# A change to a kernel

A Trainium2 kernel in raw Bass. Each change is traced through the code before it is run; then its result is given, and at the end why.

## The inputs

From the reference program:

~~~python
kernel_name = 'mk_vit_tower_d4_tok_img256_r4_af22b4'
~~~

The reference program's inputs, by name, type and shape:

~~~text
x: float32 [64, 1, 224, 224]
L0_tok_W: float32 [7, 64]
L0_tok_b: float32 [64]
L0_attn_w1: float32 [64, 64]
L0_attn_w2: float32 [64, 64]
L0_attn_w3: float32 [64, 64]
L0_attn_b3: float32 [64]
L0_attn_w0: float32 [64]
L0_ffn_Wr: float32 [64, 8]
L0_ffn_br: float32 [8]
L0_ffn_W1: float32 [8, 64, 128]
L0_ffn_b1: float32 [8, 128]
L0_ffn_W2: float32 [8, 128, 64]
L0_ffn_b2: float32 [8, 64]
L0_ffn_gamma: float32 [64]
L0_ffn_beta: float32 [64]
L1_attn_Wq: float32 [64, 64]
L1_attn_Wk: float32 [64, 64]
L1_attn_Wv: float32 [64, 64]
L1_ffn_router_w: float32 [8, 64]
L1_ffn_w1: float32 [8, 64, 64]
L1_ffn_b1: float32 [8, 64]
L1_ffn_w2: float32 [8, 64, 64]
L1_ffn_b2: float32 [8, 64]
L2_attn_time_w: float32 [512]
L2_attn_time_mix_k: float32 [1, 1, 64]
L2_attn_time_mix_v: float32 [1, 1, 64]
L2_attn_time_mix_r: float32 [1, 1, 64]
L2_attn_Wk: float32 [64, 64]
L2_attn_Wv: float32 [64, 64]
L2_attn_Wr: float32 [64, 64]
L2_attn_Wo: float32 [64, 64]
L2_ffn_Wr: float32 [64, 8]
L2_ffn_br: float32 [8]
L2_ffn_ln_g: float32 [8, 64]
L2_ffn_ln_b: float32 [8, 64]
L2_ffn_W1: float32 [8, 64, 256]
L2_ffn_b1: float32 [8, 256]
L2_ffn_W2: float32 [8, 256, 64]
L2_ffn_b2: float32 [8, 64]
L3_attn_Q: float32 [8, 64, 64]
L3_attn_E: float32 [8, 64, 64]
L3_ffn_gate_w: float32 [64, 16]
L3_ffn_gate_b: float32 [16]
L3_ffn_w1: float32 [16, 64, 128]
L3_ffn_b1: float32 [16, 128]
L3_ffn_w2: float32 [16, 128, 64]
L3_ffn_b2: float32 [16, 64]
L3_ffn_gamma: float32 [64]
L3_ffn_beta: float32 [64]
~~~

## The kernel

This version passes the check below. Parts that the changes do not touch are left out, as marked.

~~~python
import numpy as np
import concourse.bass as bass
from concourse import mybir
from contextlib import ExitStack
F32 = mybir.dt.float32
F32R = mybir.dt.float32r
BF16 = mybir.dt.bfloat16
ALU = mybir.AluOpType
ACT = mybir.ActivationFunctionType
AX = mybir.AxisListType
P = 128
NI = 64
NT = 64
D = 64
NJ = NI * NT // P
NQ = 4
QJ = NJ // NQ
HJ = NJ // 2
NG = 8
EPS = 1e-5
BIG_NEG = -3.0e38
def build(nc, a, out):
    ctx = ExitStack()
    with ctx:
        def sb(name, shape, dt=F32):
            return ctx.enter_context(nc.sbuf_tensor(name, shape, dt))
        def sem(name):
            return ctx.enter_context(nc.semaphore(name))
        H = sb("H", [P, NJ, D])
        XA = sb("XA", [P, NJ, D])
        LNB = sb("LNB", [P, 2 * NJ, D])
        XC = LNB[:, 0:NJ, :]
        SQ = LNB[:, NJ:2 * NJ, :]
        XT = sb("XT", [P, NI * NT])
        XTR = sb("XTR", [P, NI * NT], F32R)
        BIG = sb("BIG", [P, 16384])
        LNS = sb("LNS", [P, 4, NJ])
        HALFPOW = sb("HALFPOW", [P, QJ])
        RT = BIG[:, 12288:16384].rearrange("p (i j e) -> p i j e", i=8, j=NJ)
        RV = sb("RV", [P, 12, NJ])
        PS = ctx.enter_context(nc.psum_tensor("PS", [P, 8, 512], F32))
# ... lines 42 to 52 left out
        WORK = sb("WORK", [P, 2048])
        w["tokW"] = WORK[0:32, :].rearrange("p (o n) -> p o n", o=4)
        W1S = sb("W1S", [P, 2048])
        WH = sb("WH", [P, 2048], F32R)
        WL = sb("WL", [P, 2048], F32R)
        scratch = nc.dram_tensor("h_scratch", (NI, NT, D), F32, kind="Internal").ap()
# ... lines 59 to 63 left out
        class Chain:
            def __init__(self, name):
                self.s, self.n = sem(name), 0
            def link(self, eng, ins):
                self.n += 1
                ins.then_inc(self.s, 1)
                eng.wait_ge(self.s, self.n)
        dve_chain, pool_chain = Chain("dve_step"), Chain("pool_step")
        lns = {x: sem(f"ln_{x}") for x in ("sum", "mean", "centred", "squared", "var", "rstd", "out")}
        def ln_wait(eng, n, what, quarters):
            eng.wait_ge(lns[what], NQ * n + quarters)
        def q3(t, q):
            return t[:, q * QJ:(q + 1) * QJ, :]
        def bc_j(t, q):
            return t[:, q * QJ:(q + 1) * QJ].unsqueeze(2).broadcast_to([P, QJ, D])
# ... lines 79 to 102 left out
        def ln_act(s, n, behind=lambda q: None):
            for step in range(NQ + 2):
                if step < NQ:
                    ln_wait(s, n, "centred", step + 1)
                    nc.scalar.activation(q3(SQ, step), q3(XC, step), ACT.Square).then_inc(lns["squared"], 1)
                if 0 <= step - 2 < NQ:
                    behind(step - 2)
        def ln_pool(p, n):
            for q in range(NQ):
                ln_wait(p, n, "var", q + 1)
                r = LNS[:, 3, q * QJ:(q + 1) * QJ]
                pool_chain.link(p, nc.gpsimd.tensor_scalar(r, LNS[:, 2, q * QJ:(q + 1) * QJ], 1.0 / D, EPS, ALU.mult, ALU.add))
                nc.gpsimd.tensor_tensor(r, r, HALFPOW[:, 0:QJ], ALU.pow).then_inc(lns["rstd"], 1)
        UI = 8
        UN = NI // UI
        IMG = BIG[:, 0:4 * UI * 448].rearrange("p (u i c w) -> p u i c w", u=4, i=UI, c=2)
        YS = XT[:, 0:896].rearrange("p (u i w) -> p u i w", u=2, i=2)
        YTS = XT[0:112, 1024:2048].rearrange("p (u i c m) -> p u i c m", u=2, i=2, c=2)
        ZS = XT[0:32, 2048:4096].rearrange("p (b m) -> p b m", b=NI)
# ... lines 122 to 126 left out
        def tok_sp(sp):
            x = a["x"].rearrange("b o (p c) w -> p b (o c) w", c=2)
            for u in range(UN):
                if u >= 4:
                    sp.wait_ge(s_rows, u - 3)
                sp.dma_start(IMG[0:112, u % 4], x[:, u * UI:(u + 1) * UI]).then_inc(s_img[u % 4], 16)
# ... lines 133 to 173 left out
        def tok_act(s):
            for u in range(UN):
                s.wait_ge(s_rows, u + 1)
                if u >= 2:
                    s.wait_ge(s_yt, u - 1)
                nc.scalar.copy(YS[:, u % 2], PS[:, u % 2, 0:448].rearrange("p (i w) -> p i w", i=2)).then_inc(s_ys, 1)
        def tok_dve(v):
            def maps(u):
                v.wait_ge(s_z, u + 1)
                src = PS[0:32, 4 + u % 2, 0:256].rearrange("p (i g m) -> p i g m", i=2, g=4)
                dst = ZS[:, u * UI:(u + 1) * UI, :].rearrange("p (g i) m -> p i g m", i=2)
                nc.vector.tensor_copy(dst, src).then_inc(s_zs, 1)
# ... lines 186 to 195 left out
            for r in range(4):
                v.wait_ge(s_feat, r + 1)
                nc.vector.tensor_tensor(q3(H, r), PS[:, r, :].rearrange("p (s e) -> p s e", s=8),
                                        w["tokb"][:, :].unsqueeze(1).broadcast_to([P, 8, D]), ALU.add).then_inc(s_h0, 1)
        NP = NJ
        XCT = BIG[:, 12288:16384].rearrange("p (k m) -> p k m", k=NP)
        U = XT[:, 0:2048].rearrange("p (k i) -> p k i", k=NP)
        QC = XT[:, 2048:4096].rearrange("p (k i) -> p k i", k=NP)
        GATE = BIG[:, :].rearrange("p (u t i) -> p u t i", u=4, t=NI)
        MASK = SQ
        SS = XC
        ST = BIG[:, 0:2048].rearrange("p (k t) -> p k t", k=NP)
        W0S = sb("W0S", [P, 2, 32])
        s_tc, s_tcc = sem("cumulated"), sem("cumulated_copied")
        s_uq, s_uqc = sem("projected"), sem("projected_copied")
        s_preA, s_preB = sem("preact_first"), sem("preact_second")
        s_gate, s_w0 = sem("gates_done"), sem("score_weights_staged")
        s_score = sem("pair_scored")
        s_mask, s_ss = sem("mask_ready"), sem("scores_masked")
        s_st, s_stc = sem("scores_transposed"), sem("scores_t_copied")
        s_att, s_h1 = sem("attended"), sem("attended_in_h")
        s_h1st, s_h1ld = sem("h_stored"), [sem(f"h_loaded_{i}") for i in range(2)]
        def a0_pe(pe):
            for k in range(NP):
                hh, q = k // 16, k // 4
                if k % 4 == 0:
                    ln_wait(pe, 0, "out", q % 4 + 1)
                if k % 4 == 0 and q >= 4:
                    pe.wait_ge(s_tcc, q - 3)
                ins = nc.tensor.matmul(PS[:, 4 + q % 4, (k % 4) * 128:(k % 4) * 128 + 128],
                                       XA[64 * hh:64 * hh + 64, 2 * (k % 16):2 * (k % 16) + 2, :],
                                       w["IU"][64 * hh:64 * hh + 64, :], start=True, stop=True)
                if k % 4 == 3:
                    ins.then_inc(s_tc, 1)
            for i, q in enumerate(PROJ_ORDER):
                pe.wait_ge(s_tcc, 2 * q + 2)
                pe.wait_ge(s_h0, 4)
                xi = XCT[:, 8 * q:8 * q + 8, 0:64]
                xc = XCT[:, 8 * q:8 * q + 8, 64:128]
                if i >= 2:
                    pe.wait_ge(s_uqc, 2 * (i - 1))
                nc.tensor.matmul(PS[:, 2 * (i % 2), :], w["bd"][:, 0, :], xi, start=True, stop=True).then_inc(s_uq, 1)
                nc.tensor.matmul(PS[:, 2 * (i % 2) + 1, :], w["bd"][:, 1, :], xi, start=True, stop=False)
                nc.tensor.matmul(PS[:, 2 * (i % 2) + 1, :], w["bd"][:, 2, :], xc, start=False, stop=True).then_inc(s_uq, 1)
            pe.wait_ge(s_uqc, 8)
            def score(k, s, first, last):
                pe.wait_ge(s_w0, k + 1)
                for q in range(4):
                    pe.wait_ge(s_gate, 8 * k + 2 * q + 2)
                    for hh in range(2):
                        for par in range(2):
                            g = 2 * par + hh
                            ni = 16 * (q + 1)
                            ins = nc.tensor.matmul(
                                PS[32 * g:32 * g + 32, q, :].rearrange("p (t i) -> p t i", t=8)[:, :, 0:ni],
                                W0S[:, s, :],
                                GATE[:, 2 * s + hh, 16 * q:16 * q + 16, :].rearrange("p (t r) i -> p t r i", r=2)[:, :, par, 0:ni],
                                start=first, stop=last)
                    ins.then_inc(s_score, 1)
            score(0, 0, True, False)
            score(1, 1, False, False)
            with pe.Fori(1, 7) as kk:
                score(2 * kk, 0, False, False)
                score(2 * kk + 1, 1, False, False)
            score(14, 0, False, False)
            score(15, 1, False, True)
            for b in range(4):
                pe.wait_ge(s_ss, b + 1)
                for t8 in range(8):
                    t = 8 * b + t8
                    for h in range(2):
                        ins = nc.tensor.matmul(
# ... lines 268 to 270 left out
            pe.wait_ge(s_stc, 4)
            for k in range(NP):
                for h in range(2):
                    ins = nc.tensor.matmul(PS[64 * h:64 * h + 64, (k // 8) ^ h, (k % 8) * 64:(k % 8) * 64 + 64],
# ... lines 275 to 277 left out
        def a0_act(s):
            for q in range(8):
                s.wait_ge(s_tc, q + 1)
                s.wait_ge(s_rows, UN)
                nc.scalar.copy(XCT[:, 4 * q:4 * q + 4, :], PS[:, 4 + q % 4, :].rearrange("p (k m) -> p k m", k=4)
                               ).then_inc(s_tcc, 1)
            for i, q in enumerate(PROJ_ORDER):
                s.wait_ge(s_uq, 2 * i + 1)
                s.wait_ge(s_feat, 4)
                nc.scalar.copy(U[:, 8 * q:8 * q + 8, :], PS[:, 2 * (i % 2), :].rearrange("p (k m) -> p k m", k=8)
                               ).then_inc(s_uqc, 1)
                s.wait_ge(s_uq, 2 * i + 2)
                nc.scalar.activation(QC[:, 8 * q:8 * q + 8, :], PS[:, 2 * (i % 2) + 1, :].rearrange("p (k m) -> p k m", k=8),
                                     ACT.Identity, bias=w["b3"][:, 0:1]).then_inc(s_uqc, 1)
            def gates(k, s_, first):
                if not first:
                    s.wait_ge(s_score, 4 * k - 4)
                nc.scalar.copy(W0S[:, s_, :], w["w0"][:, bass.ds(k, 1), :].rearrange("p o m -> p (o m)")).then_inc(s_w0, 1)
                for q in range(4):
                    ni = 16 * (q + 1)
                    for hh in range(2):
                        if hh == 1 and q >= 2:
                            s.wait_ge(s_preB, 2 * k + q - 1)
                        else:
                            s.wait_ge(s_preA, 6 * k + PRE_ORDER.index((hh, q)) + 1)
                        g = GATE[:, 2 * s_ + hh, 16 * q:16 * q + 16, 0:ni]
                        nc.scalar.activation(g, g, ACT.Sigmoid).then_inc(s_gate, 1)
            gates(0, 0, True)
            gates(1, 1, True)
            with s.Fori(1, 8) as kk:
                gates(2 * kk, 0, False)
                gates(2 * kk + 1, 1, False)
            for b in range(4):
                s.wait_ge(s_st, b + 1)
                src = PS[:, 4 + b, :].rearrange("p (t k) -> p k t", t=16)
                nc.scalar.copy(ST[:, :, 16 * b:16 * b + 16], src).then_inc(s_stc, 1)
        def preact(eng, k, s_, hh, q, signal):
            ni = 16 * (q + 1)
            pair = k + 16 * hh
            u = U[:, bass.ds(pair, 1), 0:ni].broadcast_to([P, 16, ni])
            c = QC[:, bass.ds(pair, 1), 16 * q:16 * q + 16].rearrange("p o t -> p (o t)").unsqueeze(2).broadcast_to([P, 16, ni])
            eng.tensor_tensor(GATE[:, 2 * s_ + hh, 16 * q:16 * q + 16, 0:ni], u, c, ALU.add).then_inc(signal, 1)
        PROJ_ORDER = (0, 2, 1, 3)
        PRE_ORDER = [(0, 0), (1, 0), (0, 1), (1, 1), (0, 2), (0, 3)]
        def a0_dve(v):
            v.wait_ge(s_uqc, 4)
            v.wait_ge(s_rows, UN)
            def pre(k, s_, first):
                for hh, q in PRE_ORDER:
                    if not first and (hh == 0):
                        v.wait_ge(s_score, 4 * k - 8 + q + 1)
                    preact(nc.vector, k, s_, hh, q, s_preA)
            pre(0, 0, True)
            v.wait_ge(s_uqc, 8)
            pre(1, 1, True)
            with v.Fori(1, 8) as kk:
                pre(2 * kk, 0, False)
                pre(2 * kk + 1, 1, False)
            v.wait_ge(s_mask, 1)
            v.wait_ge(s_score, 64)
            for q in range(4):
                ni = 16 * (q + 1)
                nc.vector.tensor_tensor(SS[:, 8 * q:8 * q + 8, 0:ni],
                                        PS[:, q, :].rearrange("p (t i) -> p t i", t=8)[:, :, 0:ni],
                                        MASK[:, 8 * q:8 * q + 8, 0:ni], ALU.mult).then_inc(s_ss, 1)
            for r in range(4):
                v.wait_ge(s_att, r // 2 + 1)
                for h in range(2):
                    ins = nc.vector.tensor_tensor(half(q3(H, r), h), half(q3(H, r), h), half(bank3(r ^ h), h), ALU.add)
                ins.then_inc(s_h1, 1)
        def a0_pool(p):
            ln_wait(p, 0, "var", NQ)
            pool_chain.link(p, nc.gpsimd.memset(MASK[:, :, :], 1.0))
            for par in range(2):
                m = MASK[64 * par:64 * par + 64, :, :]
                pool_chain.link(p, nc.gpsimd.affine_select(out=m, in_=m, compare_op=ALU.is_ge, fill=0.0, base=par,
                                                           pattern=[[2, 32], [-1, 64]], channel_multiplier=0))
            ln_wait(p, 0, "out", NQ)
            nc.gpsimd.memset(SS[:, :, :], 0.0).then_inc(s_mask, 1)
            moe_weights(p, moes[0])
            p.wait_ge(s_uqc, 4)
            p.wait_ge(s_rows, UN)
            def pre(k, s_, first):
                for q in range(2, 4):
                    if not first:
                        p.wait_ge(s_score, 4 * k - 8 + q + 1)
                    preact(nc.gpsimd, k, s_, 1, q, s_preB)
            pre(0, 0, True)
            p.wait_ge(s_uqc, 8)
            pre(1, 1, True)
            with p.Fori(1, 8) as kk:
                pre(2 * kk, 0, False)
                pre(2 * kk + 1, 1, False)
        def a0_sp(sp):
            for r in range(4):
                sp.wait_ge(s_h1, r + 1)
                for h in range(2):
                    sp.dma_start(scratch[:, 32 * h + 8 * r:32 * h + 8 * r + 8, :], H[64 * h:64 * h + 64, 8 * r:8 * r + 8, :]
                                 ).then_inc(s_h1st, 16)
            h1_load(sp, 0)
        def h1_load(eng, b):
            eng.wait_ge(s_h1st, 16 * 8)
            src = scratch.rearrange("(j b) t e -> b t j e", b=2)
            for jh in range(2):
                j = slice(jh * HJ, jh * HJ + HJ)
                eng.dma_start(H[64 * b:64 * b + 64, j, :], src[b][:, j, :]).then_inc(s_h1ld[jh], 16)
        XS = BIG[:, 0:4096].rearrange("p (j c e) -> p j c e", j=NJ, c=2)
        HB = BIG[:, 4096:6144].rearrange("p (u n) -> p u n", u=4)
        HW = BIG[:, 6144:8192].rearrange("p (u n) -> p u n", u=4)
        YE = BIG[:, 8192:8704]
        WS = BIG[:, 8704:9728].bitcast(BF16).rearrange("p (j m) -> p j m", j=NJ)
        WT3 = BIG[:, 10240:12288].bitcast(BF16)
        B2S = sb("B2S", [48, 3, P], BF16)
        SMALL = sb("SMALL", [P, 256])
        moe_sems = {}
        class Moe:
            def __init__(self, n, nch, ne, act, before, pooled=False):
                self.n, self.nch, self.ne, self.act, self.pooled, self.before = n, nch, ne, act, pooled, before
                self.np = nch // 2
                units = NG * nch
                self.steps = dict(hi=NQ, split=NQ, xt=NG, xtc=NG, wprep=1, b2prep=1, **{x: 1 if pooled else 2 for x in ("logits", "gap", "tanh", "wsplit")},
                                  wt=1 if pooled else NG, wtc=1 if pooled else NG, mm1=units, hact=units, wbc=units,
                                  scaled=units, mm2=units // 2, yevac=NG, ii=NG, comb=NG,
                                  img_mean=int(pooled), img_mean_copied=int(pooled), shifted=2 * pooled, exped=2 * pooled,
# ... lines 402 to 406 left out
                for x in self.steps:
                    if x not in moe_sems:
                        moe_sems[x] = sem(f"moe_{x}")
            def __getitem__(self, name):
                return moe_sems[name]
            def value(self, name, count):
                return count + sum(m.steps[name] for m in self.before)
            def wait(self, eng, name, count):
                eng.wait_ge(moe_sems[name], self.value(name, count))
        def split_three(v, src, dst, tmp, part, signal):
            p0 = dst(0)
            dve_chain.link(v, nc.vector.tensor_copy(p0, src))
            dve_chain.link(v, nc.vector.tensor_tensor(tmp, src, p0, ALU.subtract))
            dve_chain.link(v, nc.vector.tensor_copy(dst(1), tmp))
            dve_chain.link(v, nc.vector.tensor_tensor(tmp, tmp, dst(1), ALU.subtract))
            nc.vector.tensor_copy(dst(2), tmp).then_inc(signal, 1)
        def top2(v, M, lg, pp, nj, j0=0, half_=0):
            E = M.ne
# ... lines 425 to 428 left out
            L = lambda ins: dve_chain.link(v, ins)
# ... lines 430 to 448 left out
        def moe_act_tanh(s, M, pp, nj, j0=0, half_=0):
            M.wait(s, "gap", half_ + 1)
            nc.scalar.activation(RV[0:pp, 5, j0:j0 + nj], RV[0:pp, 3, j0:j0 + nj], ACT.Tanh, scale=0.5).then_inc(M["tanh"], 1)
        def moe_weights(p, M):
            n, nch, E = M.n, M.nch, M.ne
            L = lambda ins: pool_chain.link(p, ins)
            p.wait_ge(s_late, 16 * n_late)
            p.wait_ge(s_w1[n], 16)
            cols = nch * P
            if n > 0:
                moes[n - 1].wait(p, "mm2", NG * moes[n - 1].np)
            if n == 2:
                M.wait(p, "lnb", 1)
                for e in range(E):
                    L(nc.gpsimd.tensor_scalar(W1S[:, e * 256:(e + 1) * 256], W1S[:, e * 256:(e + 1) * 256],
                                              w["lng"][:, e:e + 1], None, ALU.mult))
            L(nc.gpsimd.tensor_copy(WH[:, 0:cols], W1S[:, 0:cols]))
            nc.gpsimd.tensor_tensor(WL[:, 0:cols], W1S[:, 0:cols], WH[:, 0:cols].bitcast(F32), ALU.subtract).then_inc(M["wprep"], 1)
            e3 = 3 * E
            if n == 0:
                L(nc.gpsimd.memset(B2S[:, :, D:P], 0.0))
            src, tmp = w[f"b2_{n}"][0:e3, :], SMALL[0:e3, 0:64]
            L(nc.gpsimd.tensor_copy(B2S[0:e3, 0, 0:D], src))
            L(nc.gpsimd.tensor_tensor(tmp, src, B2S[0:e3, 0, 0:D], ALU.subtract))
            L(nc.gpsimd.tensor_copy(B2S[0:e3, 1, 0:D], tmp))
            L(nc.gpsimd.tensor_tensor(tmp, tmp, B2S[0:e3, 1, 0:D], ALU.subtract))
            nc.gpsimd.tensor_copy(B2S[0:e3, 2, 0:D], tmp).then_inc(M["b2prep"], 1)
        def split_low(v, M):
            def quarter(q):
                M.wait(v, "hi", q + 1)
                nc.vector.tensor_tensor(XS[:, q * QJ:(q + 1) * QJ, 1, :], q3(XN(M), q), XS[:, q * QJ:(q + 1) * QJ, 0, :],
                                        ALU.subtract).then_inc(M["split"], 1)
            return quarter
        def split_high(s, M):
            def quarter(q):
                ln_wait(s, (1, 2, 4, 5)[M.n], "out", q + 1)
                nc.scalar.copy(XS[:, q * QJ:(q + 1) * QJ, 0, :].bitcast(F32R), q3(XN(M), q)).then_inc(M["hi"], 1)
            return quarter
        def moe_dve(v, M):
# ... lines 488 to 501 left out
        def XN(M):
            return XC if M.n == 2 else XA
        def pooled_dve(v, M):
            E = M.ne
            L = lambda ins: dve_chain.link(v, ins)
# ... lines 507 to 512 left out
            def softmax(x, ex, step):
                L(nc.vector.tensor_reduce(r[0], x, AX.X, ALU.max))
                nc.vector.tensor_scalar(ex, x, r[0], None, ALU.subtract).then_inc(M["shifted"], 1)
                M.wait(v, "exped", step)
                L(nc.vector.tensor_reduce(r[1], ex, AX.X, ALU.add))
                L(nc.vector.reciprocal(r[2], r[1]))
                return nc.vector.tensor_scalar(x, ex, r[2], None, ALU.mult)
# ... lines 520 to 533 left out
            nc.vector.tensor_copy(WT3[0:3 * E, :].rearrange("p (b t) -> p b t", b=NI),
                                  src.unsqueeze(2).broadcast_to([3 * E, NI, NT])).then_inc(M["wtc"], 1)
        def pooled_act(s, M):
            E = M.ne
            for step in range(2):
                M.wait(s, "shifted", step + 1)
                ex = RT[0:64, 1, 0, 0:E]
                nc.scalar.activation(ex, ex, ACT.Exp).then_inc(M["exped"], 1)
        def pooled_pe(pe, M):
            E = M.ne
            for j in range(NJ):
                ins = nc.tensor.matmul(PS[0:64, 6, 2 * j:2 * j + 2], XA[:, j, :], w["pool2"][:, :], start=True, stop=True)
            ins.then_inc(M["img_mean"], 1)
            M.wait(pe, "img_mean_copied", 1)
            nc.tensor.matmul(PS[0:64, 7, 0:E], SMALL[0:64, 64:128], w["rw_0"][0:64, :], start=True, stop=True).then_inc(M["logits"], 1)
            M.wait(pe, "probs", 1)
            nc.tensor.matmul(PS[0:64, 5, 0:E], w["ones64"][:, :], RT[0:64, 0, 0, 0:E], start=True, stop=True).then_inc(M["load"], 1)
            M.wait(pe, "wsplit", 1)
            nc.tensor.transpose(PS[0:3 * E, 4, 0:32].bitcast(BF16), WS[0:64, 0, 0:3 * E], w["Ib"][0:64, 0:64]).then_inc(M["wt"], 1)
# ... lines 553 to 589 left out
                        ins = nc.tensor.transpose(PS[0:64, g % 4, i * P:(i + 1) * P], XA[:, 4 * g + i, :], w["I"][:, :])
# ... lines 591 to 605 left out
        def router_copies(s, M):
            for g in range(NG):
                M.wait(s, "router_xt", g + 1)
                nc.scalar.copy(XT[0:64, g * 512:(g + 1) * 512], PS[0:64, g % 4, :]).then_inc(M["router_xtc"], 1)
        def moe_act(s, M):
            n, nch, E = M.n, M.nch, M.ne
            for g in range(NG):
                M.wait(s, "xt", g + 1)
                nc.scalar.copy(XTR[:, g * 512:(g + 1) * 512], PS[:, g % 4, :]).then_inc(M["xtc"], 1)
            if M.pooled:
                pooled_act(s, M)
                moe_act_tanh(s, M, 64, 1)
            else:
                for hf in range(2):
                    moe_act_tanh(s, M, P, HJ, hf * HJ, hf)
                for g in range(NG):
                    M.wait(s, "wt", g + 1)
                    src = PS[0:3 * E, g % 4, 0:256].bitcast(BF16)
                    nc.scalar.copy(WT3[0:3 * E, g * 512:(g + 1) * 512], src).then_inc(M["wtc"], 1)
            moe_main_act(s, M)
        ZB, BB, YB, TB = 0, 4, 6, 7
        def moe_main_pe(pe, M):
# ... lines 628 to 630 left out
            M.wait(pe, "xtc", NG)
            M.wait(pe, "wtc", 1 if M.pooled else NG)
            SEL = w[f"sel_{n}"]
            W2 = w[f"w2_{n}"]
            def up(g, p, first, fresh_banks=False, before_last=lambda: None):
                if not first and not fresh_banks:
                    M.wait(pe, "hact", g * nch + 2 * p - 2)
                for i in range(2):
# ... lines 639 to 644 left out
                    if i == 1:
                        before_last()
                    nc.tensor.matmul(z, WL[:, c * P:(c + 1) * P], x, start=False, stop=True).then_inc(M["mm1"], 1)
                    nc.tensor.matmul(PS[:, BB + i, :], SEL[0:e3, c * P:(c + 1) * P], WT3[0:e3, bass.ds(g * 512, 512)],
                                     start=True, stop=True).then_inc(M["wbc"], 1)
            def down(g, p):
                M.wait(pe, "scaled", g * nch + 2 * p + 2)
                for i in range(2):
                    c = 2 * p + i
                    ins = nc.tensor.matmul(PS[64 * i:64 * i + 64, YB, :], W2[:, c, :], HW[:, c % 4, :],
                                           start=False, stop=(p == NPR - 1), skip_group_check=True)
                ins.then_inc(M["mm2"], 1)
            def group(g, first, last):
                def output_bank_free():
                    if not first:
                        M.wait(pe, "yevac", g)
# ... lines 661 to 673 left out
            def turn_back(g):
                M.wait(pe, "yevac", g + 1)
                for i in range(4):
                    ins = nc.tensor.matmul(PS[:, TB, i * 64:i * 64 + 64], YE[:, i * P:(i + 1) * P], w["II"][:, :],
                                           start=True, stop=True)
                ins.then_inc(M["ii"], 1)
# ... lines 680 to 685 left out
        def moe_main_act(s, M):
            n, nch = M.n, M.nch
            def group(g, first):
                for c in range(nch):
                    M.wait(s, "mm1", g * nch + c + 1)
                    if not (first and c < 4):
                        M.wait(s, "scaled", g * nch + c - 3)
                    nc.scalar.activation(HB[:, c % 4, :], PS[:, ZB + c % 4, :], M.act, bias=w[f"b1_{n}"][:, c:c + 1]
                                         ).then_inc(M["hact"], 1)
# ... lines 695 to 730 left out
            def group(g, age):
                for c in range(nch):
                    M.wait(v, "hact", g * nch + c + 1)
                    M.wait(v, "wbc", g * nch + c + 1)
                    if not (age == 0 and c < 4) and c % 2 == 0:
                        M.wait(v, "mm2", g * NPR + c // 2 - 1)
                    nc.vector.tensor_tensor(HW[:, c % 4, :], HB[:, c % 4, :], PS[:, BB + c % 2, :], ALU.mult).then_inc(M["scaled"], 1)
                    finish(g, c, [lag for lag in (3, 2, 1) if lag <= age])
            def take_out(g):
                M.wait(v, "mm2", g * NPR + NPR)
                nc.vector.tensor_copy(YE[:, :], PS[:, YB, :]).then_inc(M["yevac"], 1)
            def is_first(g):
                return isinstance(g, int) and g == 0
# ... lines 744 to 758 left out
            def add_to_h(g):
                M.wait(v, "affine", g + 1)
                if not is_first(g):
                    M.wait(v, "hcopy", g)
                hg = H[:, bass.ds(g * 4, 4), :]
                xg = XA[:, bass.ds(g * 4, 4), :]
                nc.vector.tensor_tensor(second_norm.x, hg, xg, ALU.add).then_inc(M["hsum"], 1)
# ... lines 766 to 773 left out
        class Norm:
            def __init__(self, v, M, tag, tiles, sums):
                t = tiles.rearrange("p (i j e) -> p i j e", i=3, j=4)
                self.v, self.M, self.tag = v, M, tag
                self.x, self.centred, self.square = (t[:, i] for i in range(3))
                self.sum, self.mean, self.var = (sums[:, 0, 4 * i:4 * i + 4] for i in range(3))
                self.rstd = sums[:, 1, 0:4]
            def bc(self, t):
                return t.unsqueeze(2).broadcast_to([P, 4, D])
            def stats(self, g, k, ready):
# ... lines 784 to 795 left out
                else:
                    ins = nc.vector.tensor_reduce(self.var, self.square, AX.X, ALU.add)
                ins.then_inc(self.M[self.tag + ("_step" if k < 4 else "_var")], 1)
            def scale(self, g):
                self.M.wait(self.v, self.tag + "_rstd", g + 1)
                nc.vector.tensor_tensor(XA[:, bass.ds(g * 4, 4), :], self.centred, self.bc(self.rstd), ALU.mult
                                        ).then_inc(self.M[self.tag + "_out"], 1)
        def moe_main_pool(p, M):
# ... lines 804 to 806 left out
            def rstd(tag, g):
                N = norms[tag]
                M.wait(p, tag + "_var", g + 1)
                pool_chain.link(p, nc.gpsimd.tensor_scalar(N.rstd, N.var, 1.0 / D, EPS, ALU.mult, ALU.add))
                nc.gpsimd.tensor_tensor(N.rstd, N.rstd, HALFPOW[:, 0:4], ALU.pow).then_inc(M[tag + "_rstd"], 1)
            def tiles(t, g):
                return t[:, 4 * g:4 * g + 4, :]
            def affine(g):
                M.wait(p, "na_out", g + 1)
                row = lambda name: w[f"{name}_{n}"][:, :].unsqueeze(1).broadcast_to([P, 4, D])
                pool_chain.link(p, nc.gpsimd.tensor_tensor(tiles(XA, g), tiles(XA, g), row("gamma"), ALU.mult))
                ins = nc.gpsimd.tensor_tensor(tiles(XA, g), tiles(XA, g), row("beta"), ALU.add)
                if n == 0:
                    ins.then_inc(M["affine"], 1)
                else:
                    pool_chain.link(p, ins)
                    nc.gpsimd.tensor_tensor(tiles(H, g), tiles(H, g), tiles(XA, g), ALU.add).then_inc(M["added"], 1)
            def h_from(tag, ready, g):
                M.wait(p, ready, g + 1)
                nc.gpsimd.tensor_copy(tiles(H, g), norms[tag].x).then_inc(M["hcopy"], 1)
            for g in range(NG + 1):
                if n in (0, 3) and g >= 1:
# ... lines 829 to 839 left out
        ATT = {1: "aw awc xt xtc gt gtc s v vc exp sub pt ptc norm o oh",
# ... lines 841 to 843 left out
        GT = BIG[0:64, 0:4096]
        PE_ = BIG[:, 4096:6144].rearrange("p (j k) -> p j k", j=NJ)
        PT = BIG[:, 6144:8192].rearrange("p (j k) -> p j k", j=NJ)
        VV = BIG[:, 8192:10240].rearrange("p (j k) -> p j k", j=NJ)
        AW = BIG[0:64, 10240:10304]
        def xt_pe(pe, T, M, normed):
            for g in range(NG):
                M.wait(pe, normed, g + 1)
                if g >= 2:
                    pe.wait_ge(T["xtc"], g - 1)
                for i in range(4):
                    ins = nc.tensor.transpose(PS[0:64, g % 2, i * P:(i + 1) * P], XA[:, 4 * g + i, :], w["I"][:, :])
                ins.then_inc(T["xt"], 1)
        def a1_pe(pe):
            T = att[1]
# ... lines 859 to 901 left out
        def a1_act(s):
            T = att[1]
            for g in range(NG):
                s.wait_ge(T["xt"], g + 1)
                nc.scalar.copy(XT[0:64, g * 512:(g + 1) * 512], PS[0:64, g % 2, :]).then_inc(T["xtc"], 1)
            s.wait_ge(T["aw"], 1)
            nc.scalar.mul(AW, PS[0:64, 7, 0:64], float(D) ** -0.5).then_inc(T["awc"], 1)
            for g in range(NG):
                s.wait_ge(T["gt"], g + 1)
                nc.scalar.copy(GT[:, g * 512:(g + 1) * 512], PS[0:64, 4 + g % 2, :]).then_inc(T["gtc"], 1)
            for q in range(4):
                s.wait_ge(T["sub"], q + 1)
# ... lines 914 to 920 left out
        def half(t, b):
            return t[64 * b:64 * b + 64]
        def bank3(b):
            return PS[:, b, :].rearrange("p (j e) -> p j e", j=8)
        def a1_dve(v):
            T = att[1]
# ... lines 927 to 947 left out
        KK = BIG[:, 0:2048].rearrange("p (j e) -> p j e", j=NJ)
        KV = BIG[:, 2048:4096].rearrange("p (j e) -> p j e", j=NJ)
        RR = BIG[:, 4096:6144].rearrange("p (j e) -> p j e", j=NJ)
        DN = BIG[:, 6144:8192].rearrange("p (j e) -> p j e", j=NJ)
        RWT = BIG[0:64, 8192:12288]
        XSH = XT
        def a2_pe(pe):
            T = att[2]
# ... lines 956 to 985 left out
                    ins = nc.tensor.transpose(PS[0:64, 4 + g % 2, i * P:(i + 1) * P], RR[:, 4 * g + i, :], w["I"][:, :])
# ... lines 987 to 994 left out
        def a2_act(s):
            T = att[2]
            for g in range(NG):
# ... lines 998 to 1000 left out
                src = PS[0:64, g % 2, :].rearrange("p (b t) -> p b t", b=8)
                nc.scalar.copy(shifted[:, :, 1:NT], src[:, :, 0:NT - 1]).then_inc(T["xtc"], 1)
            for j in range(NJ):
                s.wait_ge(T["kin"], j + 1)
# ... lines 1005 to 1007 left out
            for g in range(NG):
                s.wait_ge(T["rt"], g + 1)
                nc.scalar.copy(RWT[:, g * 512:(g + 1) * 512], PS[0:64, 4 + g % 2, :]).then_inc(T["rtc"], 1)
        def a2_dve(v):
            T = att[2]
# ... lines 1013 to 1021 left out
            for j in range(NJ + 1):
                if j < NJ:
                    v.wait_ge(T["s"], j + 1)
                    nc.vector.tensor_scalar(KK[:, j, :], PS[:, 2 + j % 4, 0:64], -60.0, 30.0, ALU.max, ALU.min).then_inc(T["kin"], 1)
                if j >= 1:
                    v.wait_ge(T["kexp"], j)
# ... lines 1028 to 1042 left out
        def flat(t, q):
            return q3(t, q).rearrange("p j e -> p (j e)")
        QS = BIG[:, 0:16384].rearrange("p (k n) -> p k n", k=4)
        OMS = WORK[:, 0:1024].rearrange("p (u n) -> p u n", u=2)
        RTT = WORK[:, 1024:2048].rearrange("p (u n) -> p u n", u=2)
        ZT = LNB[:, :, :].rearrange("p (u k j) e -> p u k (j e)", u=2, k=4)
        def a3_pe(pe):
            T = att[3]
# ... lines 1051 to 1104 left out
        def a3_act(s):
            T = att[3]
            for g in range(NG):
                s.wait_ge(T["xt"], g + 1)
                nc.scalar.copy(XT[0:64, g * 512:(g + 1) * 512], PS[0:64, g % 2, :])
                nc.scalar.copy(XT[64:128, g * 512:(g + 1) * 512], PS[0:64, g % 2, :]).then_inc(T["xtc"], 1)
            for u in range(4 * NG):
                g, k = u // 4, u % 4
                s.wait_ge(T["q"], u + 1)
                nc.scalar.copy(QS[:, k, g * 512:(g + 1) * 512], PS[:, 2 + u % 2, :]).then_inc(T["qc"], 1)
            for j in range(NJ):
                s.wait_ge(T["z"], j + 1)
# ... lines 1117 to 1123 left out
        def a3_dve(v):
            T = att[3]
            def tri_mask(j):
                v.wait_ge(T["om"], j + 1)
                if j == 0:
                    moes[2].wait(v, "hcopy", NG)
                if j >= 2:
                    v.wait_ge(T["z"], j - 1)
                tri = w["tri"][:, :].unsqueeze(1).broadcast_to([P, 4, 64])
                for par in range(2):
                    ins = nc.vector.tensor_tensor(OMS[:, j % 2, par * 256:par * 256 + 256].rearrange("p (k t) -> p k t", k=4),
                                                  PS[:, 2 * par + j % 2, 0:256].rearrange("p (k t) -> p k t", k=4), tri, ALU.mult)
                ins.then_inc(T["omc"], 1)
# ... lines 1137 to 1155 left out
        def _(sp):
            tok_sp(sp)
            a0_sp(sp)
            for i in (1, 2, 3):
                moes[i - 1].wait(sp, "wprep", 1)
                cols = moes[i].nch * P
                sp.dma_start(W1S[:, 0:cols], a[f"w1_{i}"]).then_inc(s_w1[i], 16)
            dst = out.rearrange("(j b) t e -> b t j e", b=2)
            moes[3].wait(sp, "added", NG)
            for b in range(2):
                sp.dma_start(dst[b], H[64 * b:64 * b + 64, :, :]).then_inc(s_out, 16)
            sp.wait_ge(s_out, 32)
# ... lines 1168 to 1231 left out
        def _(pe):
            tok_pe(pe)
            a0_pe(pe)
            moe_pe(pe, moes[0])
            a1_pe(pe)
            moe_pe(pe, moes[1])
            a2_pe(pe)
            moe_pe(pe, moes[2])
            a3_pe(pe)
            moe_pe(pe, moes[3])
def resize_matrix(n, m=8):
    scale = n / m
    centre = (np.arange(m) + 0.5) * scale - 0.5
    t = np.maximum(0, 1 - np.abs(centre[:, None] - np.arange(n)[None]) / scale)
    return t / t.sum(1, keepdims=True)
def haar(n):
    lo, hi = np.zeros((n // 2, n)), np.zeros((n // 2, n))
    i = np.arange(n // 2)
    c = 0.7071067811865476
    lo[i, 2 * i] = lo[i, 2 * i + 1] = hi[i, 2 * i] = c
    hi[i, 2 * i + 1] = -c
    return lo, hi
def constants():
# ... lines 1255 to 1263 left out
    k["IU"] = np.tile(np.concatenate([np.eye(64), up], 1), (2, 1))
    k["II"] = np.tile(np.eye(64), (2, 1))
    k["pool2"] = np.kron(np.eye(2), np.ones((64, 1))) / NT
    k["ones64"] = np.ones((64, 64))
    k["prio"] = np.tile(np.arange(16, 0, -1.0), (128, 1))
    k["cum"] = np.kron(np.eye(2), up)
    k["tri"] = np.tile(up, (2, 1))
    k["mixab"] = np.concatenate([np.tile([[1.0, 0.0]], (64, 1)), np.tile([[-1.0, 1.0]], (64, 1))])
    return {n: np.ascontiguousarray(v, np.float32) for n, v in k.items()}
def selectors(chunk_expert, ne):
    s = np.zeros((3 * ne, len(chunk_expert), 128), np.float32)
    for c, es in enumerate(chunk_expert):
        for half, e in enumerate(es):
            for part in range(3):
                s[part * ne + e, c, 64 * half:64 * half + 64] = 1
    return s.reshape(3 * ne, -1)
def bf16_bits(zeros_and_ones):
    return (zeros_and_ones != 0).astype(np.uint16) * np.uint16(0x3F80)
def laid_out(i):
# ... lines 1283 to 1286 left out
    rep = lambda v, n=128: np.tile(v.reshape(1, -1), (n, 1))
# ... lines 1288 to 1294 left out
    bd = np.zeros((128, 3, 128), np.float32)
# ... lines 1296 to 1298 left out
    a["b3"] = np.tile(f["L0_attn_b3"].reshape(-1, 1), (2, 1))
    w0 = np.zeros((128, 16, 32), np.float32)
# ... lines 1301 to 1304 left out
    def moe(n, w1, b1, w2, b2, rw, rb, chunk_expert):
        ne = w1.shape[0]
        nch = len(chunk_expert)
        a[f"w1_{n}"] = dup(w1.transpose(1, 0, 2).reshape(64, -1))
        a[f"b1_{n}"] = b1.reshape(nch, 128).T
        a[f"w2_{n}"] = w2.reshape(nch, 128, 64).transpose(1, 0, 2)
        a[f"b2_{n}"] = np.tile(b2, (3, 1))
        a[f"rw_{n}"] = dup(rw)
        a[f"rb_{n}"] = rep(rb)
        a[f"sel_{n}"] = bf16_bits(selectors(chunk_expert, ne))
# ... lines 1315 to 1340 left out
def kernel(**inputs):
    import concourse.bacc as _bacc
    from concourse.bass_utils import run_bass_kernel_spmd as _run
    nc = _bacc.Bacc("TRN2", target_bir_lowering=False, num_devices=1)
    arrays, aps = {}, {}
    for name, v in laid_out(inputs).items():
        arrays["in_" + name] = v
        aps[name] = nc.dram_tensor("in_" + name, v.shape, mybir.dt.from_np(v.dtype), kind="ExternalInput").ap()
    out = nc.dram_tensor("out_0", (NI, NT, D), F32, kind="ExternalOutput").ap()
    build(nc, aps, out)
    r = _run(nc, [arrays], core_ids=[0])
    return r.results[0]["out_0"]
~~~

## The check

Each version is built for the chip and then run in the instruction-level simulator with its race detector on. The run must end, and the outputs must be finite and agree with the reference within bounds. A version can fail by a data race, a semaphore race, a deadlock, NaN or inf, wrong values, a read of memory that it has not written, or a refusal by the build. The simulator fills memory that was never written with NaN and refuses most reads of bytes that still belong to an earlier tile.

## Change 1, to the kernel above

~~~diff
--- before.py
+++ after.py
@@ -200,16 +200,16 @@
         NP = NJ
         XCT = BIG[:, 12288:16384].rearrange("p (k m) -> p k m", k=NP)
         U = XT[:, 0:2048].rearrange("p (k i) -> p k i", k=NP)
-        QC = XT[:, 2048:4096].rearrange("p (k i) -> p k i", k=NP)
+        QCP = XT[:, 2048:2560].rearrange("p (k i) -> p k i", k=16)
         GATE = BIG[:, :].rearrange("p (u t i) -> p u t i", u=4, t=NI)
         MASK = SQ
         SS = XC
         ST = BIG[:, 0:2048].rearrange("p (k t) -> p k t", k=NP)
-        W0S = sb("W0S", [P, 2, 32])
         s_tc, s_tcc = sem("cumulated"), sem("cumulated_copied")
-        s_uq, s_uqc = sem("projected"), sem("projected_copied")
+        s_u, s_q = sem("keys_projected"), sem("queries_projected")
+        s_uc, s_qc = sem("keys_copied"), sem("queries_copied")
         s_preA, s_preB = sem("preact_first"), sem("preact_second")
-        s_gate, s_w0 = sem("gates_done"), sem("score_weights_staged")
+        s_gate = sem("gates_done")
         s_score = sem("pair_scored")
         s_mask, s_ss = sem("mask_ready"), sem("scores_masked")
         s_st, s_stc = sem("scores_transposed"), sem("scores_t_copied")
@@ -228,37 +228,27 @@
                 if k % 4 == 3:
                     ins.then_inc(s_tc, 1)
             for i, q in enumerate(PROJ_ORDER):
-                pe.wait_ge(s_tcc, 2 * q + 2)
+                pe.wait_ge(s_tcc, max(2 * q + 2, q + 5))
                 pe.wait_ge(s_h0, 4)
                 xi = XCT[:, 8 * q:8 * q + 8, 0:64]
                 xc = XCT[:, 8 * q:8 * q + 8, 64:128]
-                if i >= 2:
-                    pe.wait_ge(s_uqc, 2 * (i - 1))
-                nc.tensor.matmul(PS[:, 2 * (i % 2), :], w["bd"][:, 0, :], xi, start=True, stop=True).then_inc(s_uq, 1)
-                nc.tensor.matmul(PS[:, 2 * (i % 2) + 1, :], w["bd"][:, 1, :], xi, start=True, stop=False)
-                nc.tensor.matmul(PS[:, 2 * (i % 2) + 1, :], w["bd"][:, 2, :], xc, start=False, stop=True).then_inc(s_uq, 1)
-            pe.wait_ge(s_uqc, 8)
-            def score(k, s, first, last):
-                pe.wait_ge(s_w0, k + 1)
+                nc.tensor.matmul(PS[:, i, :], w["bd"][:, 0, :], xi, start=True, stop=True).then_inc(s_u, 1)
+                nc.tensor.matmul(PS[:, 4 + q, :], w["bd"][:, 1, :], xi, start=True, stop=False)
+                nc.tensor.matmul(PS[:, 4 + q, :], w["bd"][:, 2, :], xc, start=False, stop=True).then_inc(s_q, 1)
+            pe.wait_ge(s_uc, 4)
+            for k in range(16):
                 for q in range(4):
-                    pe.wait_ge(s_gate, 8 * k + 2 * q + 2)
+                    pe.wait_ge(s_gate, 4 * k + q + 1)
+                    ni = 16 * (q + 1)
                     for hh in range(2):
                         for par in range(2):
                             g = 2 * par + hh
-                            ni = 16 * (q + 1)
                             ins = nc.tensor.matmul(
                                 PS[32 * g:32 * g + 32, q, :].rearrange("p (t i) -> p t i", t=8)[:, :, 0:ni],
-                                W0S[:, s, :],
-                                GATE[:, 2 * s + hh, 16 * q:16 * q + 16, :].rearrange("p (t r) i -> p t r i", r=2)[:, :, par, 0:ni],
-                                start=first, stop=last)
+                                w["w0"][:, k, :],
+                                GATE[:, 2 * (k % 2) + hh, 16 * q:16 * q + 16, :].rearrange("p (t r) i -> p t r i", r=2)[:, :, par, 0:ni],
+                                start=k == 0, stop=k == 15)
                     ins.then_inc(s_score, 1)
-            score(0, 0, True, False)
-            score(1, 1, False, False)
-            with pe.Fori(1, 7) as kk:
-                score(2 * kk, 0, False, False)
-                score(2 * kk + 1, 1, False, False)
-            score(14, 0, False, False)
-            score(15, 1, False, True)
             for b in range(4):
                 pe.wait_ge(s_ss, b + 1)
                 for t8 in range(8):
@@ -282,57 +272,44 @@
                 nc.scalar.copy(XCT[:, 4 * q:4 * q + 4, :], PS[:, 4 + q % 4, :].rearrange("p (k m) -> p k m", k=4)
                                ).then_inc(s_tcc, 1)
             for i, q in enumerate(PROJ_ORDER):
-                s.wait_ge(s_uq, 2 * i + 1)
+                s.wait_ge(s_u, i + 1)
                 s.wait_ge(s_feat, 4)
-                nc.scalar.copy(U[:, 8 * q:8 * q + 8, :], PS[:, 2 * (i % 2), :].rearrange("p (k m) -> p k m", k=8)
-                               ).then_inc(s_uqc, 1)
-                s.wait_ge(s_uq, 2 * i + 2)
-                nc.scalar.activation(QC[:, 8 * q:8 * q + 8, :], PS[:, 2 * (i % 2) + 1, :].rearrange("p (k m) -> p k m", k=8),
-                                     ACT.Identity, bias=w["b3"][:, 0:1]).then_inc(s_uqc, 1)
-            def gates(k, s_, first):
-                if not first:
-                    s.wait_ge(s_score, 4 * k - 4)
-                nc.scalar.copy(W0S[:, s_, :], w["w0"][:, bass.ds(k, 1), :].rearrange("p o m -> p (o m)")).then_inc(s_w0, 1)
+                nc.scalar.activation(U[:, 8 * q:8 * q + 8, :], PS[:, i, :].rearrange("p (k m) -> p k m", k=8), ACT.Identity,
+                                     bias=w["b3"][:, 0:1]).then_inc(s_uc, 1)
+                if q >= 2:
+                    s.wait_ge(s_q, i + 1)
+                    nc.scalar.copy(QCP[:, 8 * q - 16:8 * q - 8, :], PS[:, 4 + q, :].rearrange("p (k m) -> p k m", k=8)[:, :, 32:64]
+                                   ).then_inc(s_qc, 1)
+            for k in range(16):
                 for q in range(4):
                     ni = 16 * (q + 1)
-                    for hh in range(2):
-                        if hh == 1 and q >= 2:
-                            s.wait_ge(s_preB, 2 * k + q - 1)
-                        else:
-                            s.wait_ge(s_preA, 6 * k + PRE_ORDER.index((hh, q)) + 1)
-                        g = GATE[:, 2 * s_ + hh, 16 * q:16 * q + 16, 0:ni]
-                        nc.scalar.activation(g, g, ACT.Sigmoid).then_inc(s_gate, 1)
-            gates(0, 0, True)
-            gates(1, 1, True)
-            with s.Fori(1, 8) as kk:
-                gates(2 * kk, 0, False)
-                gates(2 * kk + 1, 1, False)
+                    s.wait_ge(s_preA, 4 * k + q + 1)
+                    if q >= 2:
+                        s.wait_ge(s_preB, 2 * k + q - 1)
+                    g = GATE[:, 2 * (k % 2):2 * (k % 2) + 2, 16 * q:16 * q + 16, 0:ni]
+                    nc.scalar.activation(g, g, ACT.Sigmoid).then_inc(s_gate, 1)
             for b in range(4):
                 s.wait_ge(s_st, b + 1)
                 src = PS[:, 4 + b, :].rearrange("p (t k) -> p k t", t=16)
                 nc.scalar.copy(ST[:, :, 16 * b:16 * b + 16], src).then_inc(s_stc, 1)
-        def preact(eng, k, s_, hh, q, signal):
-            ni = 16 * (q + 1)
-            pair = k + 16 * hh
-            u = U[:, bass.ds(pair, 1), 0:ni].broadcast_to([P, 16, ni])
-            c = QC[:, bass.ds(pair, 1), 16 * q:16 * q + 16].rearrange("p o t -> p (o t)").unsqueeze(2).broadcast_to([P, 16, ni])
-            eng.tensor_tensor(GATE[:, 2 * s_ + hh, 16 * q:16 * q + 16, 0:ni], u, c, ALU.add).then_inc(signal, 1)
         PROJ_ORDER = (0, 2, 1, 3)
-        PRE_ORDER = [(0, 0), (1, 0), (0, 1), (1, 1), (0, 2), (0, 3)]
+        QCB = PS[:, 4:8, :].rearrange("p b (k i) -> p (b k) i", k=8)
         def a0_dve(v):
-            v.wait_ge(s_uqc, 4)
             v.wait_ge(s_rows, UN)
-            def pre(k, s_, first):
-                for hh, q in PRE_ORDER:
-                    if not first and (hh == 0):
+            for k in range(16):
+                if k % 8 == 0:
+                    v.wait_ge(s_uc, 2 + k // 4)
+                    v.wait_ge(s_q, 2 + k // 4)
+                for q in range(4):
+                    ni, n = 16 * (q + 1), 2 if q < 2 else 1
+                    if k >= 2:
                         v.wait_ge(s_score, 4 * k - 8 + q + 1)
-                    preact(nc.vector, k, s_, hh, q, s_preA)
-            pre(0, 0, True)
-            v.wait_ge(s_uqc, 8)
-            pre(1, 1, True)
-            with v.Fori(1, 8) as kk:
-                pre(2 * kk, 0, False)
-                pre(2 * kk + 1, 1, False)
+                    for hh in range(n):
+                        pair = k + 16 * hh
+                        u = U[:, pair:pair + 1, 0:ni].broadcast_to([P, 16, ni])
+                        c = QCB[:, pair, 16 * q:16 * q + 16].unsqueeze(2).broadcast_to([P, 16, ni])
+                        ins = nc.vector.tensor_tensor(GATE[:, 2 * (k % 2) + hh, 16 * q:16 * q + 16, 0:ni], u, c, ALU.add)
+                    ins.then_inc(s_preA, 1)
             v.wait_ge(s_mask, 1)
             v.wait_ge(s_score, 64)
             for q in range(4):
@@ -355,19 +332,18 @@
             ln_wait(p, 0, "out", NQ)
             nc.gpsimd.memset(SS[:, :, :], 0.0).then_inc(s_mask, 1)
             moe_weights(p, moes[0])
-            p.wait_ge(s_uqc, 4)
             p.wait_ge(s_rows, UN)
-            def pre(k, s_, first):
+            for k in range(16):
+                if k % 8 == 0:
+                    p.wait_ge(s_uc, 2 + k // 4)
+                    p.wait_ge(s_qc, 1 + k // 8)
                 for q in range(2, 4):
-                    if not first:
+                    ni = 16 * (q + 1)
+                    if k >= 2:
                         p.wait_ge(s_score, 4 * k - 8 + q + 1)
-                    preact(nc.gpsimd, k, s_, 1, q, s_preB)
-            pre(0, 0, True)
-            p.wait_ge(s_uqc, 8)
-            pre(1, 1, True)
-            with p.Fori(1, 8) as kk:
-                pre(2 * kk, 0, False)
-                pre(2 * kk + 1, 1, False)
+                    u = U[:, 16 + k:17 + k, 0:ni].broadcast_to([P, 16, ni])
+                    c = QCP[:, k, 16 * q - 32:16 * q - 16].unsqueeze(2).broadcast_to([P, 16, ni])
+                    nc.gpsimd.tensor_tensor(GATE[:, 2 * (k % 2) + 1, 16 * q:16 * q + 16, 0:ni], u, c, ALU.add).then_inc(s_preB, 1)
         def a0_sp(sp):
             for r in range(4):
                 sp.wait_ge(s_h1, r + 1)
~~~

### Trace

1. The diff, hunk by hunk.
 - Names: QC (32 pairs, SBUF) becomes QCP (XT[:, 2048:2560], 16 pairs by 32). W0S and s_w0 go. s_uq/s_uqc split into s_u, s_q, s_uc, s_qc.
 - a0_pe projections: wait `max(2 * q + 2, q + 5)`. Keys go to bank i and queries to bank 4 + q. The s_uqc waits go, and `pe.wait_ge(s_uc, 4)` comes before the scores.
 - a0_pe scores: unrolled over k, reading w["w0"] directly, with s_gate at 4 per k.
 - a0_act: bias moves to U, QCP copies for q >= 2, one Sigmoid per (k, q) over two GATE slots.
 - a0_dve: reads queries from PSUM through QCB; s_preA at 4 per k; waits on s_uc/s_q only at k = 0 and 8.
 - a0_pool: reads QCP; waits on s_uc/s_qc only at k = 0 and 8.

2. Are banks 4..7 free when the query projections write them? Bank 4+q last held cumulated group q+4, and its copy brings s_tcc to q+5. The waits for q = 0, 2, 1, 3 are 5, 7, 6, 8, at least q+5 each. XCT rows 8q..8q+7 need 2q+2 = 2, 6, 4, 8, also met. Keys in banks 0..3 follow `pe.wait_ge(s_h0, 4)`, after the DVE reads of those banks. Closed by the max().

3. Do the scores overwrite keys too early? Scores write banks 0..3, and `pe.wait_ge(s_uc, 4)` comes after all four key reads. The queries in banks 4..7 are untouched until the transposes. Those follow s_ss, which DVE raises after its last QCB read.

4. Counts. PE waits s_gate 4k+q+1: 1 for (0,0), 33 for (8,0), 64 for (15,3); Act makes 64. Act waits s_preA 4k+q+1, and DVE raises one per (k, q), 64 in all. s_preB is 2k+q-1: 1 and 2 at k=0, 32 at (15,3), with Pool raising 32. DVE and Pool wait s_score 4k-8+q+1: 1 at k=2, 56 at (15,3), already reachable from k-2. No cycle is seen. s_u and s_q each reach 4, s_uc 4, s_qc 2; `2 + k // 4` gives 2 and 4, `1 + k // 8` gives 1 and 2.

5. Arithmetic. Preact was u + (c + b3) and is now (u + b3) + c, the same within rounding. Pairs 0..7 are bank 4, 16..23 bank 6, and QCB[:, pair] picks bank 4 + pair//8. QCP index k holds pair 16+k, with columns 32:64 matching 16q-32 for q = 2, 3. Values are sound.

6. Operand legality. Pool reads QCP in SBUF, never PSUM. DVE has one PSUM tensor input per add and writes SBUF. The Sigmoid pattern is partition plus [2, 16, ni]. W0 goes straight from w["w0"]; its load wait is in left-out lines. Memory shrinks, as W0S goes.

7. Do the GATE writes at k = 1 meet live data? GATE is BIG in four slots of 4096 words, and slot 3 is BIG[:, 12288:16384], which is exactly XCT. At k = 0 the writes take slots 0 and 1. At k = 1, hh = 1, the slot is 2*1+1 = 3. XCT block q' (rows 8q'..8q'+7, 128 words each) covers slot-3 words 1024q' to 1024q'+1023. GATE rows 16q..16q+15 of 64 words cover 1024q to 1024q+1023. The blocks coincide.

8. Who still reads XCT then? PROJ_ORDER is (0, 2, 1, 3), so i = 2 reads block 1 and i = 3 reads block 3. Before the change, `v.wait_ge(s_uqc, 8)` and `p.wait_ge(s_uqc, 8)` stood before `pre(1, 1, True)`, so every projection had ended. In the new code DVE at k = 0 waits s_uc >= 2 and s_q >= 2, proving only i = 0 and 1. At k = 1, `k % 8 == 0` is false and `k >= 2` is false, so no wait is made at all. DVE's (k=1, q=1, hh=1) writes slot-3 words 1024..2047 (32 columns of each row of 64), which the i = 2 matmuls read as xi and xc. Only s_q >= 3 would order them.

9. Does any other chain order them? s_rows is raised by the image front end, ahead of the projections. The s_uc value 2 comes from Act after s_u 2, which precedes i = 2 on PE. DVE's own queue says nothing of PE. The next s_score wait is at k = 2. So the write and the read are unordered.

10. Pool in the same place. It waits s_uc >= 2 and s_qc >= 1; the latter follows s_q >= 2 only. At k = 1, q = 3 it writes slot-3 words 3072..4095, read by projection i = 3. q = 2 hits block 2, which i = 1 has finished. moe_weights(0) waits on loads only, so this pair is unordered too.

11. PSUM bank sharing between readers. After s_uc reaches 2, Act copies QCP from bank 6, while DVE at k = 0, hh = 1 reads bank 6 for pair 16. DVE waits on s_uc and s_q, not s_qc. The Trainium skill's PSUM page counts a ScalarE read and a VectorE read of one bank and quadrant together as a collision. Nothing keeps these apart: a second fault of the same family, though DVE's hh = 0 add may delay it in time. At k = 8 the same holds for bank 7 and the q = 3 copy.

12. Weighing. Counts, values, space and legality hold. The missing wait before k = 1 leaves the slot-3 writes unordered with the last two projections' reads of XCT on every schedule, and the bank-6 reads of Act and DVE are unordered as well. The projections may well finish in time, so values might even be right, but the race detector should report first.

Verdict before the run: it fails with a data race (chance of passing: 4 in 100).

### Result

The version failed with a data race.

~~~text
RaceCondition: Single-core race (core 0)
WRITE(BIG) without proper synchronization with prior op READ(BIG) which is PE instruction #184, but this WRITE is only synchronized with PE instructions through #182.
Prior Instruction I-4743 :  PE Matmult out=[dt.float32@PS_set+2560:[[4096, 128], [1, 512]]] in=[dt.float32@BIG_set+13312:[[16384, 128], [128, 8], [1, 64]], dt.float32@p_bd_set+128:[[384, 128], [1, 128]]] start_tensor_calc=True stop_tensor_calc=False tile_size=(128, 128) tile_position=(0, 0) 
Current Instruction I-2067 : DVE TensorTensor out=[dt.float32@BIG_set+13312:[[16384, 128], [64, 16], [1, 32]]] in=[dt.float32@XT_set+1088:[[4096, 128], [0, 16], [1, 32]], dt.float32@PS_set+3152:[[4096, 128], [1, 16], [0, 32]]] op=AluOpType.add  update:S[preact_first]++1
Prior Instruction Traceback:
  File 
~~~

## Trying a fix

Step 8 found this fault: I-2067 is DVE's (k=1, q=1, hh=1) add at BIG+13312, and I-4743 is the i=2 query matmul, PE #184, beyond the ordered #182. Pool (step 10) needs `s_q` at 4 too; step 11 needs `s_qc` before DVE's bank reads.

~~~diff
--- before.py
+++ after.py
@@ -301,4 +301,7 @@
                     v.wait_ge(s_uc, 2 + k // 4)
                     v.wait_ge(s_q, 2 + k // 4)
+                    v.wait_ge(s_qc, 1 + k // 8)
+                if k == 1:
+                    v.wait_ge(s_q, 4)
                 for q in range(4):
                     ni, n = 16 * (q + 1), 2 if q < 2 else 1
@@ -338,4 +341,6 @@
                     p.wait_ge(s_uc, 2 + k // 4)
                     p.wait_ge(s_qc, 1 + k // 8)
+                if k == 1:
+                    p.wait_ge(s_q, 4)
                 for q in range(2, 4):
                     ni = 16 * (q + 1)
~~~

`s_q` reaches 4 only after the last projection has read XCT, so both engines' slot-3 writes follow it. `s_qc` reaches 1 and 2 from Act without needing any preactivation, so no cycle arises. The remaining risk is PE's direct read of `w["w0"]`: its load wait is not printed, but Act likely made one, and `s_gate` would carry that ordering to PE. The counts otherwise stand, so a pass is expected. Chance of passing: 88 in 100.

The patched version passed the check.

The run confirms that the patched waits satisfy the check; no chip was used. The patch cures the fault. On DVE it orders slightly more than is needed: the k = 1 adds reach only XCT blocks 0 and 1, so `s_q` 3 would do there. "`s_qc` before DVE's bank reads" is needed only at k = 0; `s_score` 25 already orders k = 8. No run tested the Pool wait or `s_qc` alone. The forecast's w0 load wait guesses at left-out lines.

## Why change 1 failed

The rule, from the overview page of the Trainium skill, is that engines are ordered only by semaphores and unsynchronised access to the same memory is a real hazard. In the passing kernel `v.wait_ge(s_uqc, 8)` and `p.wait_ge(s_uqc, 8)` kept every write to slot 3 behind the projections.

A chip has the same unordered pair; whether the bytes clash depends on timing, not run.

The trace in hindsight. Steps 7 to 9 decided it, and the message confirms the DVE pair. Step 8's "Only s_q >= 3 would order them" is too narrow: `s_uc` 4 would as well, because Act raises it after the i = 3 key matmul, which PE completes after both i = 2 query matmuls. Step 10 says "moe_weights(0) waits on loads only"; its `pool_chain.link` calls also wait on Pool's own steps, which still order nothing against PE. Its Pool pair at q = 3 is real by the code but the message does not name it. Step 11's bank-6 reads by Act and DVE at k = 0 were a second fault in the failing version, by the code and the skill's PSUM page; the message does not name it, and the patched version lacks it, through `v.wait_ge(s_qc, 1 + k // 8)`. Step 11 is false on bank 7: before its first add at k = 8 DVE waits for `s_score` 25, which PE raises only after `s_gate` 25, and Act raises `s_gate` only after both of its QCP copies, so that pair was already ordered. Step 3 on the transposes and step 6 on the load of w0 rest on left-out lines.

To carry over. When one all-done wait is split into finer ones, list every buffer that the old wait protected, aliases included, and find for each engine's first write to each alias a wait, its own or one reached through other engines' waits, that follows the last read of those bytes. Test the iterations that fall between the guards, here k = 1 between `k % 8 == 0` and `k >= 2`.
